# Reordering the first preparation of the Mamba phase on TensorE, ScalarE and VectorE

A Trainium2 kernel in raw Bass, reviewed for correctness before it was run.

## The reference

~~~python
import numpy as np
import jax
import jax.numpy as jnp
def _softmax(x, axis=-1):
    return jax.nn.softmax(x, axis=axis)
def _gelu(x):
    return jax.nn.gelu(x, approximate=True)
def _silu(x):
    return jax.nn.silu(x)
def _sigmoid(x):
    return jax.nn.sigmoid(x)
def _layernorm(x, axis=-1, eps=1e-05):
    m = jnp.mean(x, axis=axis, keepdims=True)
    v = jnp.var(x, axis=axis, keepdims=True)
    return (x - m) / jnp.sqrt(v + eps)
def _scatter_add(tgt, idx, src, axis=0):
    return tgt.at[idx].add(src)
def _segment_sum(src, seg, n):
    return jax.ops.segment_sum(src, seg, n)
kernel_name = 'mk_recurrent_d2_jaxref_r8_3e0e69'
def setup_inputs(seed: int=0):
    np.random.seed(seed)
    _w = jnp.asarray
    def _L0_attn_setup():
        import jax, jax.numpy as jnp
        import numpy as np
        BASE_THETA = 0.5
        K_DOP = 0.2
        K_NOR = 0.15
        K_SERO = 0.1
        DIM = 128
        key = jax.random.key(seed)
        ks = jax.random.split(key, 9)
        scale = 1.0 / np.sqrt(DIM)
        x = jax.random.normal(ks[0], (2, 256, DIM), dtype=jnp.float32)
        Wq = jax.random.normal(ks[1], (DIM, DIM), dtype=jnp.float32) * scale
        bq = jnp.zeros((DIM,), dtype=jnp.float32)
        Wk = jax.random.normal(ks[2], (DIM, DIM), dtype=jnp.float32) * scale
        bk = jnp.zeros((DIM,), dtype=jnp.float32)
        Wv = jax.random.normal(ks[3], (DIM, DIM), dtype=jnp.float32) * scale
        bv = jnp.zeros((DIM,), dtype=jnp.float32)
        Wo = jax.random.normal(ks[4], (DIM, DIM), dtype=jnp.float32) * scale
        bo = jnp.zeros((DIM,), dtype=jnp.float32)
        return {'x': x, 'Wq': Wq, 'bq': bq, 'Wk': Wk, 'bk': bk, 'Wv': Wv, 'bv': bv, 'Wo': Wo, 'bo': bo}
    _L0_attn_in = _L0_attn_setup()
    def _L0_ffn_setup():
        import jax, jax.numpy as jnp
        import numpy as np
        H = 128
        I = 256
        E = 8
        B, S = (2, 512)
        EPS = 1e-05
        INIT = 0.02
        def _layernorm(x, w, b):
            mu = jnp.mean(x, axis=-1, keepdims=True)
            var = jnp.mean(jnp.square(x - mu), axis=-1, keepdims=True)
            return (x - mu) * jax.lax.rsqrt(var + EPS) * w + b
        key = jax.random.key(seed)
        ks = jax.random.split(key, 9)
        return {'hidden_states': jax.random.normal(ks[0], (B, S, H), jnp.float32), 'ln_w': jnp.ones((H,), jnp.float32), 'ln_b': jnp.zeros((H,), jnp.float32), 'router_w': jax.random.normal(ks[1], (H, E), jnp.float32) * INIT, 'gate_w': jax.random.normal(ks[2], (E, H, I), jnp.float32) * INIT, 'up_w': jax.random.normal(ks[3], (E, H, I), jnp.float32) * INIT, 'down_w': jax.random.normal(ks[4], (E, I, H), jnp.float32) * INIT, 'sh_gate': jax.random.normal(ks[5], (H, I), jnp.float32) * INIT, 'sh_up': jax.random.normal(ks[6], (H, I), jnp.float32) * INIT, 'sh_down': jax.random.normal(ks[7], (I, H), jnp.float32) * INIT}
    _L0_ffn_in = _L0_ffn_setup()
    def _L1_attn_setup():
        import jax, jax.numpy as jnp
        import numpy as np
        BATCH, L, D_MODEL = (2, 128, 128)
        D_STATE, D_CONV, EXPAND = (16, 4, 2)
        D_INNER = EXPAND * D_MODEL
        DT_RANK = max(1, -(-D_MODEL // 16))
        def _forward(x, W_in, conv_w, conv_b, W_x, W_dt, b_dt, A_log, D, W_out):
            xv = x @ W_in
            xc = jnp.transpose(xv, (0, 2, 1))
            xc = jax.lax.conv_general_dilated(xc, conv_w, window_strides=(1,), padding=[(D_CONV - 1, 0)], dimension_numbers=('NCH', 'OIH', 'NCH'), feature_group_count=D_INNER)
            xv = jnp.transpose(xc, (0, 2, 1)) + conv_b
            xv = jax.nn.silu(xv)
            ssm = xv @ W_x
            dt_raw = ssm[..., :DT_RANK]
            Bp = ssm[..., DT_RANK:DT_RANK + D_STATE]
            Cp = ssm[..., DT_RANK + D_STATE:]
            delta = jax.nn.softplus(dt_raw @ W_dt + b_dt)
            A = -jnp.exp(A_log)
            dA = jnp.exp(delta[..., None] * A)
            dBx = delta[..., None] * Bp[:, :, None, :] * xv[..., None]
            def comb(c1, c2):
                a1, b1 = c1
                a2, b2 = c2
                return (a1 * a2, a2 * b1 + b2)
            _, h = jax.lax.associative_scan(comb, (dA, dBx), axis=1)
            y = jnp.einsum('bldn,bln->bld', h, Cp)
            y = y + xv * D
            return y @ W_out
        key = jax.random.key(seed)
        ks = jax.random.split(key, 10)
        s = 0.02
        x = jax.random.normal(ks[0], (BATCH, L, D_MODEL), jnp.float32)
        W_in = jax.random.normal(ks[1], (D_MODEL, D_INNER), jnp.float32) * s
        conv_w = jax.random.normal(ks[2], (D_INNER, 1, D_CONV), jnp.float32) * s
        conv_b = jax.random.normal(ks[3], (D_INNER,), jnp.float32) * s
        W_x = jax.random.normal(ks[4], (D_INNER, DT_RANK + 2 * D_STATE), jnp.float32) * s
        W_dt = jax.random.normal(ks[5], (DT_RANK, D_INNER), jnp.float32) * s
        b_dt = jax.random.normal(ks[6], (D_INNER,), jnp.float32) * s
        A_log = jnp.log(jnp.broadcast_to(jnp.arange(1, D_STATE + 1, dtype=jnp.float32), (D_INNER, D_STATE)))
        D = jnp.ones((D_INNER,), jnp.float32)
        W_out = jax.random.normal(ks[7], (D_INNER, D_MODEL), jnp.float32) * s
        return {'x': x, 'W_in': W_in, 'conv_w': conv_w, 'conv_b': conv_b, 'W_x': W_x, 'W_dt': W_dt, 'b_dt': b_dt, 'A_log': A_log, 'D': D, 'W_out': W_out}
    _L1_attn_in = _L1_attn_setup()
    def _L1_ffn_setup():
        import jax, jax.numpy as jnp
        import numpy as np
        DIM = 128
        HIDDEN = 384
        SCALE = 1.0 / 127.0
        def _dequant(w_int, dtype):
            return w_int.astype(dtype) * jnp.asarray(SCALE, dtype)
        key = jax.random.key(seed)
        k_x, k_g, k_u, k_d = jax.random.split(key, 4)
        x = jax.random.normal(k_x, (4, 256, DIM), dtype=jnp.float32)
        w_gate = jax.random.randint(k_g, (HIDDEN, DIM), -127, 128, dtype=jnp.int32)
        w_up = jax.random.randint(k_u, (HIDDEN, DIM), -127, 128, dtype=jnp.int32)
        w_down = jax.random.randint(k_d, (DIM, HIDDEN), -127, 128, dtype=jnp.int32)
        return {'x': x, 'w_gate': w_gate, 'w_up': w_up, 'w_down': w_down}
    _L1_ffn_in = _L1_ffn_setup()
    _d = {'L0_attn_x': _L0_attn_in['x'], 'L0_attn_Wq': _L0_attn_in['Wq'], 'L0_attn_bq': _L0_attn_in['bq'], 'L0_attn_Wk': _L0_attn_in['Wk'], 'L0_attn_bk': _L0_attn_in['bk'], 'L0_attn_Wv': _L0_attn_in['Wv'], 'L0_attn_bv': _L0_attn_in['bv'], 'L0_attn_Wo': _L0_attn_in['Wo'], 'L0_attn_bo': _L0_attn_in['bo'], 'L0_ffn_ln_w': _L0_ffn_in['ln_w'], 'L0_ffn_ln_b': _L0_ffn_in['ln_b'], 'L0_ffn_router_w': _L0_ffn_in['router_w'], 'L0_ffn_gate_w': _L0_ffn_in['gate_w'], 'L0_ffn_up_w': _L0_ffn_in['up_w'], 'L0_ffn_down_w': _L0_ffn_in['down_w'], 'L0_ffn_sh_gate': _L0_ffn_in['sh_gate'], 'L0_ffn_sh_up': _L0_ffn_in['sh_up'], 'L0_ffn_sh_down': _L0_ffn_in['sh_down'], 'L1_attn_W_in': _L1_attn_in['W_in'], 'L1_attn_conv_w': _L1_attn_in['conv_w'], 'L1_attn_conv_b': _L1_attn_in['conv_b'], 'L1_attn_W_x': _L1_attn_in['W_x'], 'L1_attn_W_dt': _L1_attn_in['W_dt'], 'L1_attn_b_dt': _L1_attn_in['b_dt'], 'L1_attn_A_log': _L1_attn_in['A_log'], 'L1_attn_D': _L1_attn_in['D'], 'L1_attn_W_out': _L1_attn_in['W_out'], 'L1_ffn_w_gate': _L1_ffn_in['w_gate'], 'L1_ffn_w_up': _L1_ffn_in['w_up'], 'L1_ffn_w_down': _L1_ffn_in['w_down']}
    _x0 = _d['L0_attn_x']
    _d['L0_attn_x'] = jax.random.normal(jax.random.fold_in(jax.random.key(seed), 1), (8, 512, 128), dtype=_x0.dtype)
    del _x0
    return _d
def reference(L0_attn_x, L0_attn_Wq, L0_attn_bq, L0_attn_Wk, L0_attn_bk, L0_attn_Wv, L0_attn_bv, L0_attn_Wo, L0_attn_bo, L0_ffn_ln_w, L0_ffn_ln_b, L0_ffn_router_w, L0_ffn_gate_w, L0_ffn_up_w, L0_ffn_down_w, L0_ffn_sh_gate, L0_ffn_sh_up, L0_ffn_sh_down, L1_attn_W_in, L1_attn_conv_w, L1_attn_conv_b, L1_attn_W_x, L1_attn_W_dt, L1_attn_b_dt, L1_attn_A_log, L1_attn_D, L1_attn_W_out, L1_ffn_w_gate, L1_ffn_w_up, L1_ffn_w_down):
    def _L0_attn_ref(x, Wq, bq, Wk, bk, Wv, bv, Wo, bo):
        import jax, jax.numpy as jnp
        import numpy as np
        BASE_THETA = 0.5
        K_DOP = 0.2
        K_NOR = 0.15
        K_SERO = 0.1
        DIM = 128
        q = jnp.einsum('bsd,ed->bse', x, Wq) + bq
        k = jnp.einsum('bsd,ed->bse', x, Wk) + bk
        v = jnp.einsum('bsd,ed->bse', x, Wv) + bv
        qk = jnp.einsum('bsd,btd->bst', q, k)
        theta = BASE_THETA + K_DOP * jax.nn.sigmoid(qk) + K_NOR * jnp.tanh(qk) + K_SERO * jax.nn.relu(qk)
        attn = jax.nn.softmax(theta, axis=-1)
        out = jnp.einsum('bst,btd->bsd', attn, v)
        return jnp.einsum('bsd,ed->bse', out, Wo) + bo
    def _L0_ffn_ref(hidden_states, ln_w, ln_b, router_w, gate_w, up_w, down_w, sh_gate, sh_up, sh_down):
        import jax, jax.numpy as jnp
        import numpy as np
        H = 128
        I = 256
        E = 8
        B, S = (2, 512)
        EPS = 1e-05
        INIT = 0.02
        def _layernorm(x, w, b):
            mu = jnp.mean(x, axis=-1, keepdims=True)
            var = jnp.mean(jnp.square(x - mu), axis=-1, keepdims=True)
            return (x - mu) * jax.lax.rsqrt(var + EPS) * w + b
        b, s, h = hidden_states.shape
        normed = _layernorm(hidden_states, ln_w, ln_b)
        xf = normed.reshape(-1, h)
        logits = xf @ router_w
        top_idx = jnp.argmax(logits, axis=-1)
        top_score = jax.nn.sigmoid(jnp.max(logits, axis=-1))
        def body(acc, ew):
            g, u, d, e = ew
            w = jnp.where(top_idx == e, top_score, 0.0)[:, None]
            xe = xf * w
            hmid = jax.nn.silu(xe @ g) * (xe @ u)
            return (acc + hmid @ d, None)
        routed, _ = jax.lax.scan(body, jnp.zeros_like(xf), (gate_w, up_w, down_w, jnp.arange(E)))
        shared = jax.nn.silu(xf @ sh_gate) * (xf @ sh_up) @ sh_down
        moe_out = (routed + shared).reshape(b, s, h)
        return hidden_states + moe_out
    def _L1_attn_ref(x, W_in, conv_w, conv_b, W_x, W_dt, b_dt, A_log, D, W_out):
        import jax, jax.numpy as jnp
        import numpy as np
        BATCH, L, D_MODEL = (2, 128, 128)
        D_STATE, D_CONV, EXPAND = (16, 4, 2)
        D_INNER = EXPAND * D_MODEL
        DT_RANK = max(1, -(-D_MODEL // 16))
        def _forward(x, W_in, conv_w, conv_b, W_x, W_dt, b_dt, A_log, D, W_out):
            xv = x @ W_in
            xc = jnp.transpose(xv, (0, 2, 1))
            xc = jax.lax.conv_general_dilated(xc, conv_w, window_strides=(1,), padding=[(D_CONV - 1, 0)], dimension_numbers=('NCH', 'OIH', 'NCH'), feature_group_count=D_INNER)
            xv = jnp.transpose(xc, (0, 2, 1)) + conv_b
            xv = jax.nn.silu(xv)
            ssm = xv @ W_x
            dt_raw = ssm[..., :DT_RANK]
            Bp = ssm[..., DT_RANK:DT_RANK + D_STATE]
            Cp = ssm[..., DT_RANK + D_STATE:]
            delta = jax.nn.softplus(dt_raw @ W_dt + b_dt)
            A = -jnp.exp(A_log)
            dA = jnp.exp(delta[..., None] * A)
            dBx = delta[..., None] * Bp[:, :, None, :] * xv[..., None]
            def comb(c1, c2):
                a1, b1 = c1
                a2, b2 = c2
                return (a1 * a2, a2 * b1 + b2)
            _, h = jax.lax.associative_scan(comb, (dA, dBx), axis=1)
            y = jnp.einsum('bldn,bln->bld', h, Cp)
            y = y + xv * D
            return y @ W_out
        return _forward(x, W_in, conv_w, conv_b, W_x, W_dt, b_dt, A_log, D, W_out)
    def _L1_ffn_ref(x, w_gate, w_up, w_down):
        import jax, jax.numpy as jnp
        import numpy as np
        DIM = 128
        HIDDEN = 384
        SCALE = 1.0 / 127.0
        def _dequant(w_int, dtype):
            return w_int.astype(dtype) * jnp.asarray(SCALE, dtype)
        wg = _dequant(w_gate, x.dtype)
        wu = _dequant(w_up, x.dtype)
        wd = _dequant(w_down, x.dtype)
        gate = jnp.einsum('bsd,hd->bsh', x, wg)
        up = jnp.einsum('bsd,hd->bsh', x, wu)
        h = jax.nn.silu(gate) * up
        return jnp.einsum('bsh,dh->bsd', h, wd)
    x = L0_attn_x
    xn = _layernorm(x, axis=-1)
    s = _L0_attn_ref(xn, L0_attn_Wq, L0_attn_bq, L0_attn_Wk, L0_attn_bk, L0_attn_Wv, L0_attn_bv, L0_attn_Wo, L0_attn_bo)
    g = _silu(_L0_ffn_ref(xn, L0_ffn_ln_w, L0_ffn_ln_b, L0_ffn_router_w, L0_ffn_gate_w, L0_ffn_up_w, L0_ffn_down_w, L0_ffn_sh_gate, L0_ffn_sh_up, L0_ffn_sh_down))
    x = x + s * g
    xn = _layernorm(x, axis=-1)
    s = _L1_attn_ref(xn, L1_attn_W_in, L1_attn_conv_w, L1_attn_conv_b, L1_attn_W_x, L1_attn_W_dt, L1_attn_b_dt, L1_attn_A_log, L1_attn_D, L1_attn_W_out)
    g = _silu(_L1_ffn_ref(xn, L1_ffn_w_gate, L1_ffn_w_up, L1_ffn_w_down))
    x = x + s * g
    return x
_drawn_inputs = setup_inputs
def setup_inputs(seed=0):
    import zlib
    import numpy as np
    out = dict(_drawn_inputs(seed))
    spreads = {'L0_attn_bq': (0.0, 0.8),
     'L0_attn_bk': (0.0, 0.8),
     'L0_attn_bv': (0.0, 0.1),
     'L0_attn_bo': (0.0, 0.1),
     'L0_ffn_ln_w': (1.0, 0.6),
     'L0_ffn_ln_b': (0.0, 0.8),
     'L1_attn_D': (1.0, 0.2)}
    factors = {'L0_ffn_router_w': 8.0,
     'L0_ffn_gate_w': 8.0,
     'L0_ffn_up_w': 8.0,
     'L0_ffn_down_w': 8.0,
     'L0_ffn_sh_gate': 8.0,
     'L0_ffn_sh_up': 8.0,
     'L0_ffn_sh_down': 8.0,
     'L1_attn_W_x': 64.0,
     'L1_attn_W_dt': 186.925,
     'L1_attn_b_dt': 64.0,
     'L1_attn_A_log': 200.0}
    for name, (base, spread) in spreads.items():
        noise = np.random.default_rng([zlib.crc32(name.encode()), seed]).standard_normal(out[name].shape)
        drawn = base * np.exp(spread * noise) if base else spread * noise
        out[name] = jnp.asarray(drawn.astype(out[name].dtype))
    for name, factor in factors.items():
        out[name] = (out[name] * factor).astype(out[name].dtype)
    return out
~~~

## The kernel before

This version passed the check below.

Parts that the change does not touch are left out, as marked.

~~~python
import concourse.bass as bass
from concourse import mybir
from contextlib import ExitStack
def attention_moe_mamba_ffn(nc, t, out):
    fp32 = mybir.dt.float32
    i32 = mybir.dt.int32
    u32 = mybir.dt.uint32
    ALU = mybir.AluOpType
    ACT = mybir.ActivationFunctionType
    X = mybir.AxisListType.X
    ds = bass.ds
    P = 128
    NB, L, D = t["x"].shape
    TPB = L // P
    NT = NB * TPB
    NE = t["router"].shape[1]
    I = t["gate"].shape[2]
    KI = I // P
    SLOT_TILES = NT + NE
    LN_EPS = 1e-5
    DI = t["W_in"].shape[1]
    KH = DI // P
    NS = t["A_log"].shape[1]
    TAPS = t["conv_w"].shape[1]
    RX = t["W_x"].shape[1]
    RDT = RX - 2 * NS
    HID = t["wg"].shape[1]
    KF = HID // P
    DEQUANT = 1.0 / 127.0
    A_LOG_MAX = 80.0
    ctx = ExitStack()
    with ctx:
        def sb(name, shape, dt=fp32):
            return ctx.enter_context(nc.sbuf_tensor(name, shape, dt))
        def sem(name):
            return ctx.enter_context(nc.semaphore(name))
        ROW = D + 1
        SPARE = SLOT_TILES * P // 4
        xs_dram = nc.dram_tensor("xs_dram", [SLOT_TILES * P, ROW], fp32, kind="Internal").ap()
        moe_dram = nc.dram_tensor("moe_dram", [NT * P + SPARE, D], fp32, kind="Internal").ap()
        bt_dram = nc.dram_tensor("bt_dram", [NB, NS, L], fp32, kind="Internal").ap()
# ... lines 42 to 50 left out
        psum = ctx.enter_context(nc.psum_tensor("psum", [P, 8, 512], fp32))
# ... lines 52 to 59 left out
        A = sb("A", [P, KH, NS])
# ... lines 61 to 68 left out
        def sb(name, shape, dt=fp32):
            return layer0.enter_context(nc.sbuf_tensor(name, shape, dt))
        WE = 2 * I + KI * D
# ... lines 72 to 113 left out
        with ExitStack() as ph:
            def sb1(name, shape, dt=fp32):
                return ph.enter_context(nc.sbuf_tensor(name, shape, dt))
# ... lines 117 to 142 left out
            S = {n: sem("p1_" + n) for n in
# ... lines 144 to 416 left out
        with ExitStack() as ph:
            def sb3(name, shape, dt=fp32):
                return ph.enter_context(nc.sbuf_tensor(name, shape, dt))
# ... lines 420 to 423 left out
            U = sb3("U", [P, L])
            W = sb3("W", [P, 2, L])
            PR = sb3("PR", [P, 2, L])
            PT = sb3("PT", [P, 2, TPB, P])
# ... lines 428 to 437 left out
            S = {n: sem("p3_" + n) for n in names}
# ... lines 439 to 442 left out
            UN = 4
            over = xnT_all[:, :]
            XN = 8
# ... lines 446 to 452 left out
            E = {n: sem("p4_" + n) for n in ("xT_ps", "xT", "gu_ps", "th", "ha", "hm", "hT_ps", "hT", "y_ps", "y")}
# ... lines 454 to 844 left out
        with ExitStack() as ph:
            def sb6(name, shape, dt=fp32):
                return ph.enter_context(nc.sbuf_tensor(name, shape, dt))
            NP = NS // 2
            R = 4
            RA = 2
            ON_ACT = (5, 7, 9, 15)
            ON_DVE = tuple(n for n in range(NS) if n not in ON_ACT)
# ... lines 853 to 881 left out
            GROUPS = ((0,), (1, 2), (3, 4, 5, 6, 7))
# ... lines 883 to 892 left out
            F = {n: sem("p5_" + n) for n in ("col", "si", "sg", "x1", "bn", "mv", "var", "std", "rs", "xn", "xT_ps", "xT")}
# ... lines 894 to 903 left out
            S = {n: sem("p6_" + n) for n in names}
# ... lines 905 to 1026 left out
                            for h in range(KH):
                                i = 2 * q + h
                                pool.wait_ge(S["scan"], at(b, "scan", i + 1 - R))
                                nc.gpsimd.tensor_tensor(dbx[:, i % R, :, :], B_pair(q),
                                                        du[:, p, h:h + 1, :].to_broadcast([P, 2, L]), ALU.mult)\
                                    .then_inc(S["dbx"], 1)
                        if prep:
                            drives()
                    elif end:
                        sum_scaled(b - 1, 2)
                        sum_scaled(b - 1, 3)
                        output()
                rounds(pool, round_)
            @block.tensor
            def _(pe):
                def mm(o, l, r, start=True, stop=True):
                    return nc.tensor.matmul(o, l, r, start=start, stop=stop)
                def x_in(c, h):
                    if h == 0:
                        pe.wait_ge(S["hf"], at(c - 1, "hf", 0))
                    else:
                        pe.wait_ge(S["G1"], at(c - 1, "G1", 0))
                    for d in range(TAPS):
                        ins = mm(bank[bM[h]][:, d:L], W_taps[:, TAPS - 1 - d, h * P:(h + 1) * P],
                                 xn1T_all[:, ds(c * L, L - d)], d == 0, d == TAPS - 1)
                    ins.then_inc(S["xv_ps"], 1)
                def round_(b, p, scan, prep, ahead, end):
                    bS, bC, bD = (bM[1], bM[1], bM) if scan else (0, 1, (2, 3))
                    def w(n, c):
                        pe.wait_ge(S[n], at(b + 1, n, c))
                    def project(n):
                        if not scan:
                            return
                        q = n // 2
                        pe.wait_ge(S["scan"], at(b, "scan", 2 * q + 2))
                        drained(pe, b, n - 2)
                        for j in range(TPB):
                            for h in range(KH):
                                ins = mm(bank[Gb[n % 2]][:, j * P:(j + 1) * P],
                                         hring[:, (2 * q + h) % R, n % 2, j * P:(j + 1) * P], W_out[:, h, :],
                                         h == 0, h == KH - 1)
                        ins.then_inc(S["G"], 1)
                    def ffn_up(k):
                        if prep:
                            w("rl", KH)
                        else:
                            pe.wait_ge(S["G1"], at(b, "G1", 0))
                        pe.wait_ge(S["hf"], at(b, "hf", k))
                        mm(bank[bM[0]], wgu[:, k * P:(k + 1) * P], xn1T_all[:, ds(b * L, L)])
                        mm(bank[bM[1]], wgu[:, HID + k * P:HID + (k + 1) * P], xn1T_all[:, ds(b * L, L)])\
                            .then_inc(S["ff_ps"], 1)
                    def ssm():
                        w("xv", KH)
                        for h in range(KH):
                            ins = mm(bank[bM[0]][0:RX, :], W_x[:, h, :], xv[:, h, :], h == 0, h == KH - 1)
                        ins.then_inc(S["ssm_ps"], 1)
                    def C_rows():
                        w("ssm", 1)
                        if scan:
                            w("acc0", 1)
                        for j in range(TPB):
                            ins = nc.tensor.transpose(bank[bC][:, j * P:(j + 1) * P],
                                                      ssmT[:, j * P:(j + 1) * P], ident)
                        ins.then_inc(S["C_ps"], 1)
                    def dt(h):
                        w("ssm", 1)
                        if h and scan:
                            w("C", 1)
                        mm(bank[bD[h]], W_dt[:, h * P:(h + 1) * P], ssmT[:, :]).then_inc(S["dt_ps"], 1)
                    def skip():
                        for j in range(TPB):
                            for h in range(KH):
                                ins = mm(bank[bS][:, j * P:(j + 1) * P], xv[:, h, j * P:(j + 1) * P],
                                         W_outD[:, h, :], h == 0, h == KH - 1)
                        ins.then_inc(S["acc_ps"], 1)
                    def ffn_down():
                        pe.wait_ge(S["hf"], at(b, "hf", KF))
                        for j in range(TPB):
                            for k in range(KF):
                                ins = mm(bank[bM[1]][:, j * P:(j + 1) * P], hff[:, k, j * P:(j + 1) * P], wd[:, k, :],
                                         k == 0, k == KF - 1)
                        ins.then_inc(S["dn_ps"], 1)
                    def first_preparation():
                        ssm()
                        dt(0)
                        dt(1)
                        turn(1)
                        turn(2)
                        skip()
                        C_rows()
                        pe.wait_ge(F["xT"], 2)
                        x_in(b + 2, 0)
                        x_in(b + 2, 1)
                        turn(3)
                        turn(4)
                        turn(5)
                        turn(6)
                        turn(7)
                    if scan and prep and not end:
                        pe.wait_ge(F["xT"], NB)
                    if prep and not scan:
                        first_preparation()
                        return
                    for q in range(NP):
                        if q:
                            project(2 * q - 2)
                            project(2 * q - 1)
                        if prep:
                            if q == 0:
                                ssm()
                                skip()
                            elif q == 1:
                                C_rows()
                                dt(0)
                                dt(1)
                        if scan:
                            if 2 <= q < 5:
                                ffn_up(q - 2)
                            elif q == 5:
                                ffn_down()
                        if q >= 6 and ahead:
                            x_in(b + 2, q - 6)
                    project(NS - 2)
                    project(NS - 1)
                def turn(i):
                    pe.wait_ge(F["xn"], i + 1)
                    if i >= 2:
                        pe.wait_ge(F["xT"], i - 1)
                    for j in range(TPB):
                        ins = nc.tensor.transpose(bank[Gb[i % 2]][:, j * P:(j + 1) * P], xn1[:, i % 4, j, :], ident)
                    ins.then_inc(F["xT_ps"], 1)
                pe.wait_ge(s_set, 1)
                turn(0)
                pe.wait_ge(F["xT"], 1)
                x_in(0, 0)
                x_in(0, 1)
                rounds(pe, round_)
            @block.scalar
            def _(act):
                nc.scalar.activation(std1[:, 0:1], b_dt[:, 0:1], ACT.Silu)
                def decays(b, p, q):
                    if q == 0:
                        act.wait_ge(S["delta"], at(b, "delta", 1))
                    for h in range(KH):
                        i = 2 * q + h
                        act.wait_ge(S["scan"], at(b, "scan", i + 1 - RA))
                        for k in range(2):
                            ins = nc.scalar.activation(dA[:, i % RA, k, 1:L], delta[:, p, h, 1:L], ACT.Exp,
                                                       scale=A[:, h, 2 * q + k:2 * q + k + 1])
                        ins.then_inc(S["dA"], 1)
                def gates(i):
                    act.wait_ge(s_moe[i % 2], 16 * (i // 2 + 1))
                    if i >= 2:
                        act.wait_ge(F["sg"], i - 1)
                    nc.scalar.activation(g_w[:, i % 2, :], res_all[:, i * TPB:(i + 1) * TPB, :]
                                         .rearrange("p j d -> p (j d)"), ACT.Silu).then_inc(F["si"], 1)
                def roots(g):
                    act.wait_ge(F["var"], g + 1)
                    c = slice(GROUPS[g][0] * TPB, (GROUPS[g][-1] + 1) * TPB)
                    nc.scalar.activation(std1[:, c], var1[:, c], ACT.Sqrt, bias=eps1[:, 0:1], scale=1.0 / D).then_inc(F["std"], 1)
                def turned(i):
                    act.wait_ge(F["xT_ps"], i + 1)
                    nc.scalar.activation(xn1T_all[:, i * L:(i + 1) * L], bank[Gb[i % 2]], ACT.Copy).then_inc(F["xT"], 1)
                def conv_silu(c, h):
                    act.wait_ge(S["xv_ps"], at(c, "xv_ps", h + 1))
                    act.wait_ge(S["xv"], at(c, "xv", h + 1 - KH))
                    nc.scalar.activation(tc_[:, h, :], bank[bM[h]], ACT.Tanh, bias=convb[:, h:h + 1])\
                        .then_inc(S["tc"], 1)
                    act.wait_ge(S["tc"], at(c, "tc", h + 1))
                    nc.scalar.activation(bank[bM[h]], bank[bM[h]], ACT.Identity, bias=convb[:, h:h + 1])\
                        .then_inc(S["yh"], 1)
                def scale_state(c, p, i):
                    n = ON_ACT[i]
                    act.wait_ge(S["G"], at(c, "G", n + 1))
                    act.wait_ge(S["C"], at(c, "C", 1))
                    act.wait_ge(S["accP"], at(c, "accP", max(i, 1) + 1 - len(ON_ACT)))
                    for j in range(TPB):
                        ins = nc.scalar.activation(ts[:, i, j, :], bank[Gb[n % 2]][:, j * P:(j + 1) * P], ACT.Copy,
                                                   scale=Cc[:, p, j, n:n + 1])
                    ins.then_inc(S["ts"], 1)
                def round_(b, p, scan, prep, ahead, end):
                    bS, bC, bD = (bM[1], bM[1], bM) if scan else (0, 1, (2, 3))
                    def w(n, c):
                        act.wait_ge(S[n], at(b + 1, n, c))
                    def ffn_tanh(k):
                        act.wait_ge(S["ff_ps"], at(b, "ff_ps", k + 1))
                        act.wait_ge(S["fa"], at(b, "fa", k))
                        nc.scalar.activation(tf[:, :], bank[bM[0]], ACT.Tanh, scale=0.5).then_inc(S["tf"], 1)
                    def ssm_out():
                        w("ssm_ps", 1)
                        w("dt_ps", 0)
                        act.wait_ge(s_bst, (b + 2) * 16)
                        nc.scalar.activation(ssmT[0:RX, :], bank[bM[0]][0:RX, :], ACT.Copy).then_inc(S["ssm"], 1)
                    def C_out():
                        w("C_ps", 1)
                        drained(act, b - 1, NS - 1)
                        drained(act, b - 1, NS - 2)
                        nc.scalar.activation(Cc[:, 1 - p, :, :],
                                             bank[bC].rearrange("p (j n) -> p j n", n=P)
                                             [:, :, RDT + NS:RX], ACT.Copy)\
                            .then_inc(S["C"], 1)
                    def abs_relu(h):
                        w("dt_ps", h + 1)
                        w("corr", 0)
                        w("lg", 0)
                        w("delta", 0)
                        nc.scalar.activation(ab[:, h, :], bank[bD[h]], ACT.Abs, bias=b_dt[:, h:h + 1])
                        nc.scalar.activation(rl[:, h, :], bank[bD[h]], ACT.Relu, bias=b_dt[:, h:h + 1])\
                            .then_inc(S["rl"], 1)
                    def exp_neg():
                        w("rl", KH)
                        nc.scalar.activation(ab[:, :, :], ab[:, :, :], ACT.Exp, scale=-1.0).then_inc(S["ey"], 1)
                    def ln_one_plus():
                        w("ey", 1)
                        w("delta", 0)
                        nc.scalar.activation(lg[:, :, :], ab[:, :, :], ACT.Ln, bias=1.0).then_inc(S["lg"], 1)
                    def one_plus():
                        w("ey", 1)
                        w("delta", 0)
                        nc.scalar.activation(e1[:, :, :], ab[:, :, :], ACT.Identity, bias=1.0).then_inc(S["t"], 1)
                    def one_minus():
                        w("t", 1)
                        nc.scalar.activation(e1[:, :, :], e1[:, :, :], ACT.Identity, bias=1.0, scale=-1.0)\
                            .then_inc(S["e1"], 1)
                    def skip_out():
                        w("acc_ps", 1)
                        act.wait_ge(S["acc"], at(b - 1, "acc", TPB))
                        nc.scalar.activation(skip_sb[:, 1 - p, :, :], bank[bS].rearrange("p (j d) -> p j d", d=D),
                                             ACT.Copy)\
                            .then_inc(S["acc0"], 1)
                    def gate_tanh():
                        act.wait_ge(S["dn_ps"], at(b, "dn_ps", 1))
                        act.wait_ge(S["G1"], at(b, "G1", 0))
                        nc.scalar.activation(tg[:, :], bank[bM[1]], ACT.Tanh).then_inc(S["tg"], 1)
                    def first_preparation():
                        ssm_out()
                        abs_relu(0)
                        abs_relu(1)
                        exp_neg()
                        ln_one_plus()
                        one_plus()
                        one_minus()
                        turned(1)
                        turned(2)
                        skip_out()
                        C_out()
                        roots(2)
                        decays(b + 1, 1 - p, 0)
                        conv_silu(b + 2, 0)
                        conv_silu(b + 2, 1)
                        turned(3)
                        turned(4)
                        turned(5)
                        turned(6)
                        turned(7)
                    if prep and not scan:
                        first_preparation()
                        return
                    for q in range(NP):
                        if scan and q + 1 < NP:
                            decays(b, p, q + 1)
                        if q == 0 and end:
                            scale_state(b - 1, 1 - p, 3)
                        if scan and 3 <= q < 6:
                            scale_state(b, p, q - 3)
                        if scan and 2 <= q < 5:
                            ffn_tanh(q - 2)
                        if scan and q == 5:
                            gate_tanh()
                        if not prep:
                            continue
                        if q == 0:
                            ssm_out()
                            skip_out()
                        elif q == 1:
                            C_out()
                            abs_relu(0)
                            abs_relu(1)
                            exp_neg()
                        elif q == 2:
                            ln_one_plus()
                        elif q == 3:
                            one_plus()
                            one_minus()
                        elif q == 6 and ahead:
                            conv_silu(b + 2, 0)
                        elif q == 7:
                            decays(b + 1, 1 - p, 0)
                            if ahead:
                                conv_silu(b + 2, 1)
                gates(0)
                roots(0)
                gates(1)
                turned(0)
                gates(2)
                gates(3)
                gates(4)
                conv_silu(0, 0)
                gates(5)
                conv_silu(0, 1)
                gates(6)
                gates(7)
                roots(1)
                rounds(act, round_)
            @block.vector
            def _(dve):
                nc.vector.memset(eps1[:, :], LN_EPS)
                nc.vector.memset(ssmT[:, :], 0.0).then_inc(s_set, 1)
                def rows_of(a, i):
                    return a[:, i * TPB:(i + 1) * TPB, :].rearrange("p j d -> p (j d)")
                def residual(i):
                    dve.wait_ge(F["si"], i + 1)
                    if i >= 2:
                        dve.wait_ge(F["x1"], i - 1)
                    nc.vector.tensor_tensor(sg[:, i % 2, :], g_w[:, i % 2, :], rows_of(attn_all, i), ALU.mult)\
                        .then_inc(F["sg"], 1)
                    dve.wait_ge(F["sg"], i + 1)
                    nc.vector.tensor_tensor(rows_of(x_all, i), rows_of(x_all, i), sg[:, i % 2, :], ALU.add)\
                        .then_inc(F["x1"], 1)
                    dve.wait_ge(F["x1"], i + 1)
                    for j in range(i * TPB, (i + 1) * TPB):
                        ins = nc.vector.bn_stats(stats[:, j, :], x_all[:, j, :])
                    ins.then_inc(F["bn"], 1)
                linked = [0]
                def link(ins):
                    linked[0] += 1
                    ins.then_inc(F["mv"], 1)
                    dve.wait_ge(F["mv"], linked[0])
                def moments(g):
                    c = slice(GROUPS[g][0] * TPB, (GROUPS[g][-1] + 1) * TPB)
                    dve.wait_ge(F["bn"], GROUPS[g][-1] + 1)
                    me, mo = stats[:, c, 1], stats[:, c, 4]
                    nc.vector.tensor_tensor(tmp1[:, c], me, mo, ALU.subtract)
                    nc.vector.tensor_tensor(mean1[:, c], me, mo, ALU.add)
                    link(nc.vector.tensor_tensor(var1[:, c], stats[:, c, 2], stats[:, c, 5], ALU.add))
                    nc.vector.tensor_scalar(mean1[:, c], mean1[:, c], 0.5, None, ALU.mult)
                    link(nc.vector.tensor_tensor(tmp1[:, c], tmp1[:, c], tmp1[:, c], ALU.mult))
                    nc.vector.scalar_tensor_tensor(var1[:, c], tmp1[:, c], 0.25 * D, var1[:, c], ALU.mult, ALU.add)\
                        .then_inc(F["var"], 1)
                def norms(g):
                    c = slice(GROUPS[g][0] * TPB, (GROUPS[g][-1] + 1) * TPB)
                    dve.wait_ge(F["std"], g + 1)
                    nc.vector.reciprocal(rs1[:, c], std1[:, c]).then_inc(F["rs"], 1)
                    dve.wait_ge(F["rs"], g + 1)
                    for i in GROUPS[g]:
                        if i >= 4:
                            dve.wait_ge(F["xT_ps"], i - 3)
                        for j in range(TPB):
                            k = i * TPB + j
                            ins = nc.vector.tensor_scalar(xn1[:, i % 4, j, :], x_all[:, k, :], mean1[:, k:k + 1],
                                                          rs1[:, k:k + 1], ALU.subtract, ALU.mult)
                        ins.then_inc(F["xn"], 1)
                def round_(b, p, scan, prep, ahead, end):
                    def w(n, c):
                        dve.wait_ge(S[n], at(b + 1, n, c))
                    def ws(n, c):
                        dve.wait_ge(S[n], at(b, n, c))
                    def scans(q):
                        if not scan:
                            return
                        for h in range(KH):
                            i = 2 * q + h
                            ws("dA", i + 1)
                            ws("dbx", i + 1)
                            ws("G", 2 * (q + 1 - 2))
                            nc.vector.tensor_tensor_scan(hring[:, i % R, :, :].rearrange("p n l -> p (n l)"),
                                                         dA[:, i % RA, :, :].rearrange("p n l -> p (n l)"),
                                                         dbx[:, i % R, :, :].rearrange("p n l -> p (n l)"),
                                                         0.0, ALU.mult, ALU.add).then_inc(S["scan"], 1)
                    def add_state(b, p, m):
                        dve.wait_ge(S["G"], at(b, "G", m + 1))
                        if m == 0:
                            dve.wait_ge(S["acc0"], at(b, "acc0", 1))
                            dve.wait_ge(S["C"], at(b, "C", 1))
                            dve.wait_ge(S["os"], at(b - 2, "os", 1))
                        i = ON_DVE.index(m)
                        for j in range(TPB):
                            if i:
                                dve.wait_ge(S["acc"], at(b, "acc", (i - 1) * TPB + j + 1))
                            nc.vector.scalar_tensor_tensor(acc[:, p, j, :], bank[Gb[m % 2]][:, j * P:(j + 1) * P],
                                                           Cc[:, p, j, m:m + 1],
                                                           acc[:, p, j, :] if i else skip_sb[:, p, j, :],
                                                           ALU.mult, ALU.add).then_inc(S["acc"], 1)
                    def conv_gate(h):
                        if h == 0:
                            w("acc_ps", 0)
                            w("du", 0)
                        w("yh", h + 1)
                        nc.vector.scalar_tensor_tensor(xv[:, h, :], tc_[:, h, :], 1.0, bank[bM[h]],
                                                       ALU.add, ALU.mult).then_inc(S["xv"], 1)
                    def first_columns():
                        w("C", 1)
                        w("acc0", 1)
                        w("rl", KH)
                        nc.vector.memset(dA[:, :, :, 0:1], 0.0).then_inc(F["col"], 1)
                    def softplus_high():
                        w("lg", 1)
                        w("rl", KH)
                        nc.vector.tensor_tensor(lg[:, :, :], lg[:, :, :], rl[:, :, :], ALU.add).then_inc(S["sp"], 1)
                    def softplus_low():
                        w("e1", 1)
                        nc.vector.tensor_tensor(e1[:, :, :], ab[:, :, :], e1[:, :, :], ALU.add).then_inc(S["corr"], 1)
                    def deltas():
                        w("sp", 1)
                        w("corr", 1)
                        nc.vector.tensor_tensor(delta[:, 1 - p, :, :], e1[:, :, :], lg[:, :, :], ALU.add)\
                            .then_inc(S["delta"], 1)
                    def drives():
                        w("delta", 1)
                        nc.vector.tensor_tensor(du[:, 1 - p, :, :], delta[:, 1 - p, :, :], xv[:, :, :], ALU.mult)\
                            .then_inc(S["du"], 1)
                    def ffn_hidden(k):
                        ws("tf", k + 1)
                        ws("hf", k)
                        nc.vector.scalar_tensor_tensor(fa[:, :], tf[:, :], 1.0, bank[bM[0]], ALU.add, ALU.mult)\
                            .then_inc(S["fa"], 1)
                        ws("fa", k + 1)
                        ws("dn_ps", 0)
                        nc.vector.scalar_tensor_tensor(hff[:, k, :], fa[:, :], 0.5, bank[bM[1]], ALU.mult, ALU.mult)\
                            .then_inc(S["hf"], 1)
                    def gate():
                        ws("tg", 1)
                        dve.wait_ge(S["og"], at(b - 1, "og", 0))
                        nc.vector.scalar_tensor_tensor(G1[:, p, :], tg[:, :], 1.0, bank[bM[1]], ALU.add, ALU.mult)\
                            .then_inc(S["G1"], 1)
                    def first_preparation():
                        conv_gate(0)
                        residual(4)
                        conv_gate(1)
                        residual(5)
                        norms(1)
                        residual(6)
                        residual(7)
                        moments(2)
                        first_columns()
                        softplus_high()
                        softplus_low()
                        deltas()
                        drives()
                        norms(2)
                    if prep and not scan:
                        first_preparation()
                        return
                    for q in range(NP):
                        scans(q)
                        if scan and 3 <= q < 6:
                            ffn_hidden(q - 3)
                        if q == 0:
                            if prep:
                                conv_gate(0)
                                conv_gate(1)
                            if end:
                                for m in (NS - 2, NS - 1):
                                    if m in ON_DVE:
                                        add_state(b - 1, 1 - p, m)
                        elif scan:
                            for m in (2 * q - 2, 2 * q - 1):
                                if m in ON_DVE:
                                    add_state(b, p, m)
                        if scan and q == 6:
                            gate()
                residual(0)
                moments(0)
                norms(0)
                residual(1)
                residual(2)
                moments(1)
                residual(3)
                rounds(dve, round_)
_RENAME = {"x": "L0_attn_x", "Wv": "L0_attn_Wv", "bq": "L0_attn_bq", "bk": "L0_attn_bk", "bv": "L0_attn_bv",
           "bo": "L0_attn_bo", "ln_w": "L0_ffn_ln_w", "ln_b": "L0_ffn_ln_b", "router": "L0_ffn_router_w",
           "gate": "L0_ffn_gate_w", "up": "L0_ffn_up_w", "down": "L0_ffn_down_w", "sh_gate": "L0_ffn_sh_gate",
           "sh_up": "L0_ffn_sh_up", "sh_down": "L0_ffn_sh_down", "W_in": "L1_attn_W_in", "conv_b": "L1_attn_conv_b",
           "W_x": "L1_attn_W_x", "W_dt": "L1_attn_W_dt", "b_dt": "L1_attn_b_dt", "A_log": "L1_attn_A_log",
           "D": "L1_attn_D", "W_out": "L1_attn_W_out"}
_TRANSPOSED = {"WqT": "L0_attn_Wq", "WkT": "L0_attn_Wk", "WoT": "L0_attn_Wo", "wg": "L1_ffn_w_gate",
               "wu": "L1_ffn_w_up", "wd": "L1_ffn_w_down"}
def _shape_constants(tiles, experts):
    import numpy as np
    p = np.arange(128)
    over = np.ones((128, 1), np.float32)
    parts = [np.eye(128), (p[:, None] < p[None, :]), np.ones((128, 128)), over * (128 * np.arange(tiles)),
             over * np.arange(tiles + experts), over * (np.arange(experts) - experts)]
    return np.ascontiguousarray(np.concatenate([a.astype(np.float32) for a in parts], axis=1))
def kernel(**inputs):
    import numpy as _np
    import concourse.bacc as _bacc
    from concourse import mybir as _mybir
    from concourse.bass_utils import run_bass_kernel_spmd as _run
    arrays = {n: _np.ascontiguousarray(inputs[m]) for n, m in _RENAME.items()}
    arrays |= {n: _np.ascontiguousarray(_np.asarray(inputs[m]).T) for n, m in _TRANSPOSED.items()}
    arrays["conv_w"] = _np.ascontiguousarray(_np.asarray(inputs["L1_attn_conv_w"])[:, 0, :])
    nb, length, d = arrays["x"].shape
    arrays["const"] = _shape_constants(nb * length // 128, arrays["router"].shape[1])
    nc = _bacc.Bacc("TRN2", target_bir_lowering=False, num_devices=1)
    t = {n: nc.dram_tensor(f"in_{n}_dram", a.shape, _mybir.dt.from_np(a.dtype), kind="ExternalInput").ap()
         for n, a in arrays.items()}
    out = nc.dram_tensor("out_dram", (nb, length, d), _mybir.dt.float32, kind="ExternalOutput").ap()
    attention_moe_mamba_ffn(nc, t, out)
    r = _run(nc, [{f"in_{n}_dram": a for n, a in arrays.items()}], core_ids=[0])
    return r.results[0]["out_dram"]
~~~

## The change

The change shortens the start-up of the scan phase, where batch 0 is prepared before any scan runs. ScalarE evacuates the skip product and the C rows before the two transposed activations, so their PSUM banks free sooner. The second half of batch 1's input projection moves behind two more transposes on TensorE and ScalarE alike. VectorE computes softplus and delta before it clears the first decay columns, so it no longer stalls on the C and skip evacuations ahead of that chain.

~~~diff
--- before.py
+++ after.py
@@ -1115,11 +1115,11 @@
                         skip()
                         C_rows()
                         pe.wait_ge(F["xT"], 2)
                         x_in(b + 2, 0)
-                        x_in(b + 2, 1)
                         turn(3)
                         turn(4)
+                        x_in(b + 2, 1)
                         turn(5)
                         turn(6)
                         turn(7)
                     if scan and prep and not end:
@@ -1265,18 +1265,18 @@
                         exp_neg()
                         ln_one_plus()
                         one_plus()
                         one_minus()
+                        skip_out()
+                        C_out()
                         turned(1)
                         turned(2)
-                        skip_out()
-                        C_out()
                         roots(2)
                         decays(b + 1, 1 - p, 0)
                         conv_silu(b + 2, 0)
-                        conv_silu(b + 2, 1)
                         turned(3)
                         turned(4)
+                        conv_silu(b + 2, 1)
                         turned(5)
                         turned(6)
                         turned(7)
                     if prep and not scan:
@@ -1457,12 +1457,12 @@
                         norms(1)
                         residual(6)
                         residual(7)
                         moments(2)
-                        first_columns()
                         softplus_high()
                         softplus_low()
                         deltas()
+                        first_columns()
                         drives()
                         norms(2)
                     if prep and not scan:
                         first_preparation()
~~~

## The check

The check is the build for the chip, then a run in the instruction-level simulator with its race detector on. The run must end, and the outputs must be finite and agree with the reference within bounds. The ways it can end:

A. it passes
B. a data race: two accesses to the same memory (SBUF, PSUM or DRAM) that nothing orders, a PSUM bank conflict among them
C. a semaphore race: a wait that different increments can meet, or an increment or clear that is not ordered with a wait and can change what the wait sees
D. deadlock or hang: instructions wait on each other for ever, whether the build finds the cycle, the simulator stops, or the run times out
E. NaN or inf turns up in an output or on the way
F. wrong values: finite, but they differ from the reference by more than the check allows
G. a read of memory that was never written or still holds another tile's data, or an access out of bounds
H. the build refuses the kernel: no space, an operand or instruction that the hardware rules do not allow, or a check of the builder such as low-precision accumulation
I. the chip stops the program with an error

## The review, before the run

Only `first_preparation` changes, and it runs once, with b = -1. Later rounds keep their order.

**Where `dA` lives.** Its definition is not shown, but its place can be inferred. It holds RA * 2 * L = 2 * 2 * 512 fp32, which is four banks. `first_columns` waits for `C`, `acc0` and `rl`, the evacuations of banks 1, 0 and 2/3 under `bS, bC, bD = ... (0, 1, (2, 3))`. Scan rounds avoid those banks. So `dA` is PSUM banks 0 to 3, one bank per (slot, k), and column 0 shares a bank with columns 1 to 511.

**Column clear against the first decays (least trust).** VectorE writes `nc.vector.memset(dA[:, :, :, 0:1], 0.0)` in all four banks. ScalarE writes `dA[:, i % RA, k, 1:L]` in `decays(b + 1, 1 - p, 0)`, for i = 0 and 1, also all four banks.
- The waits in `decays` are `S["delta"]` at 1 and `S["scan"]` at a target of zero or below. The ScalarE block contains no wait on `F["col"]`.
- Before the change the memset preceded `deltas()` on VectorE, so the delta increment also covered the memset.
- Now `deltas()` comes first. The increment that releases `decays` can fire while the memset is still to be issued.
- In the other direction, `first_columns` waits for `C`, `acc0` and `rl`, all of which ScalarE produces before `decays`. `roots(2)` needs only `var`, from `moments(2)`, which is also earlier than the memset.

No edge remains either way. The bytes are disjoint (column 0 against 1:L), so values would probably survive in a simulator. The banks and partitions are the same, though. The Trainium skill's PSUM page says two engines on one bank and quadrant collide even at different addresses, and that writes against writes count. Other work between `one_minus` and `decays` on ScalarE may separate the two in time, but that is not ordering.

**Memset against the first scan.** Both run on VectorE. `norms(2)` waits for its own `F["rs"]` increment after the memset, so the memset has completed before `scans(0)`. Safe.

**Deadlock.**
- TensorE runs `turn(1)` and `turn(2)` before `skip()`. They need `xn` 2 and 3 from `norms(1)`, and `turn(2)` needs `xT` 1 from the earlier `turned(0)`. So `skip_out` and `C_out` ahead of `turned(1)` cannot block.
- `x_in(1, 0)` waits for `xT` 2, which `turned(1)` supplies.
- `turn(3)` needs `xn` 4 and `xT` 2. `turn(4)` needs `xn` 5 and `xT` 3. `norms(2)` provides the former; at i = 7 it needs `xT_ps` 4, which is `turn(3)`.
- `conv_silu(1, 1)` after `turned(4)` matches `x_in(1, 1)` after `turn(4)`. `turn(5)` needs `xT` 4 from `turned(3)`, which precedes that `conv_silu`.
- `first_columns` needs `C` and `acc0`, neither of which depends on delta.

No cycle found.

**Counts.** `xv_ps`, `tc`, `yh`, `xT_ps` and `xT` each increment in the same order and number as before. `x_in(1, 0)` still takes `xv_ps` to 3 and `x_in(1, 1)` to 4.

**Other PSUM reuse.**
- `x_in(1, 0)` overwrites `bM[0]` after `C_rows` has waited for `ssm`.
- `x_in(1, 1)` overwrites `bM[1]`, whose old contents were consumed before `xv` reached KH.
- `turn(i)` waits for `xT` i-1 before reusing its `Gb` bank.
- ScalarE's reads of banks 2 and 3 are known complete before its own `decays` writes, through `e1` and then `delta`, and the C, skip and dt products were complete by then.

The reuse of the `bM` and `Gb` banks, and of banks 2 and 3 after ScalarE's reads, is safe.

**Numerics, shapes, initialisation.** No operand, shape or dtype changes. Column 0 is still cleared before any scan reads it, and the decays never write it.

The remaining doubt is whether the detector judges PSUM by bank or only by bytes.

Chances: A 0.21, B 0.71, C 0.01, D 0.03, E 0.005, F 0.01, G 0.01, H 0.005, I 0.01.

Forecast: B.

## The result

The version failed with a data race.

~~~text
PsumBankConflict: PSUM bank conflict (core 0): Activation WRITE(psum) and the earlier DVE WRITE(psum) both use PSUM bank 0, partitions 0-31, and nothing orders them: the earlier instruction is DVE instruction #576 and engine Activation is only synchronized with DVE instructions through #575. Two engines may not access one 2048-byte PSUM bank within the same 32-partition quadrant at the same time, reads included and whether or not their bytes overlap (here partitions 0-127 on DVE and 0-127 on Activation): the bank is one single-ported RAM per partition and the hardware does not arbitrate. On trn2 the NEFF runs to completion and NRT reports TRAINIUM_NC_ERROR_TYPE_PSUM_COLLISION (NRT_EXEC_COMPLETED_WITH_ERR, code 1004), a colliding read can return corrupted data and a colliding Activation or DVE write is mostly dropped; measured for every pairing of a PE write, an Activation read or write and a DVE read or write in one block, clean across quadrants and across banks. Order the two with a semaphore wait, or put them on different banks. (neuron-cc's scheduler fences such pairs, in a pass concourse does not run; Tile serializes the accesses to each PSUM bank.)
Prior Instruction I-7876 : DVE Memset wait:S[p6_rl]>=6 out=[dt.float32@psum_set:[[4096, 128], [512, 4]]] mode=Const constant=0  update:S[p5_col]++1
Current Instruction I-6816 : ACT Activation wait:S[p6_scan]>=31 out=[dt.float32@psum_set+1:[[4096, 128], [1, 511]]] in=[dt.float32@delta_set+1:[[2048, 128], [1, 511]], 0, dt.float32@A_set:[[32, 128], [1, 1]], 0] func=ActivationFunctionType.Exp 
~~~

## The repair

A later version passed the same check. Against the failing version:

~~~diff
--- before.py
+++ after.py
@@ -1454,20 +1454,20 @@
                         residual(4)
                         conv_gate(1)
                         residual(5)
                         norms(1)
                         residual(6)
                         residual(7)
                         moments(2)
                         softplus_high()
                         softplus_low()
+                        first_columns()
                         deltas()
-                        first_columns()
                         drives()
                         norms(2)
                     if prep and not scan:
                         first_preparation()
                         return
                     for q in range(NP):
                         scans(q)
                         if scan and 3 <= q < 6:
                             ffn_hidden(q - 3)
~~~

## Why

**The fault.** The change moves `first_columns()` on VectorE from before `softplus_high()` to after `deltas()`. That function issues `nc.vector.memset(dA[:, :, :, 0:1], 0.0).then_inc(F["col"], 1)`. The tool prints its output as `psum_set:[[4096, 128], [512, 4]]`: one fp32 element at a step of 512, four times, which is column 0 of four PSUM banks.

ScalarE writes columns 1 to 511 of the same banks in `decays(b + 1, 1 - p, 0)`. Its waits are `act.wait_ge(S["delta"], at(b, "delta", 1))` and the one on `S["scan"]`. The ScalarE block has no wait on `F["col"]`.

Before the change the memset stood ahead of `deltas()` in VectorE's in-order stream, so the `delta` increment also told ScalarE that the clear was done. After the change that increment is issued one step too early. ScalarE may start its Exp while the memset is waiting or running.

**How the message arises.**
- The printed waits fit batch 0 if each count starts two batches ahead. `rl>=6` is 2 * 2 + 2 with KH = 2. `scan>=31` is 2 * 16 + (0 + 1 - 2), with 16 scans per batch and i = 0. The definition of `at` is left out, so that base is inferred from the numbers.
- The Activation reads `A_set` at offset 0 and writes `psum_set+1`. That is h = 0, k = 0 of `decays(0, ..., 0)`, in bank 0.
- The memset is DVE #576 and ScalarE is synchronized only through #575. This agrees with `deltas()` standing directly before the memset.
- The bytes are disjoint, but the tool judges by bank and 32-partition quadrant.

Nothing else joins the two. The last VectorE result that ScalarE waits for before `delta` is `F["var"]` in `roots(2)`, from `moments(2)`, which is also ahead of the memset. The exposed writes are those for i = 0 and 1, two per i, in all four banks; the tool stopped at the first. From i = 2 on, `decays` waits for a scan of this batch, and the scans follow the memset on VectorE.

**The repair.** It moves only `first_columns()` to just before `deltas()`. VectorE then issues the memset ahead of the instruction that increments `delta`, and `decays` already waits for `delta`. This restores a real ordering and is a cure, not a silenced check. The clear still comes after `softplus_high()` and `softplus_low()`, so part of the intended reordering survives.

The other changes stay in the passing version and are not the cause: `x_in(b + 2, 1)` after `turn(4)`, `conv_silu(b + 2, 1)` after `turned(4)`, and `skip_out()` with `C_out()` ahead of `turned(1)`. They may alter timing, but they add or remove no edge between the memset and the decays.

**Not settled.** A ScalarE wait on `F["col"]` before the first decays should also order the pair (not run). The evidence does not show how far apart the two instructions ran, nor whether the values would have been right without the detector.

## On a chip

Yes, if the two overlap in time: the Trainium skill's PSUM page reports that a ScalarE write and a VectorE write in one bank and quadrant raise a collision error even on disjoint columns, and that the colliding writes are mostly dropped. By the code, a lost clear at k = 1 would leave a stale factor in column 0, where the flattened scan carries state over from k = 0. Whether they overlap in this kernel on a chip is not shown.

## The review in hindsight

The review was right. What decided it was placing `dA` in banks 0 to 3 from the waits of `first_columns`, then listing every wait of `decays` and finding that "The ScalarE block contains no wait on `F["col"]`". It also saw that in the earlier order the `delta` increment had covered the memset.

One step was inexact. It put the wait on `S["scan"]` "at a target of zero or below", while the tool prints 31. Likewise it gave `xv_ps` as 3 and 4 without allowing for a starting base. `at` is left out, so the number could not be read. The conclusion holds all the same: no scan of any batch has run by then, so that wait orders nothing against the memset.

The closing doubt, bank or bytes, is answered by the message: "whether or not their bytes overlap".

## What to carry to other kernels

When an instruction is moved later in an engine's stream, list the semaphore increments it used to precede. Any of them may have been publishing its completion to another engine. A semaphore that is incremented but not waited on by the engine that needs it, like `F["col"]` on ScalarE here, is a sign that the order may rest on the instruction's position ahead of some other increment, as it did here with `delta`. For PSUM, make this check by bank and 32-partition quadrant, because disjoint columns do not make two engines' accesses safe.
